# Output staging and turn loops of the four-engine recommender kernel: a single y buffer with one store semaphore, and the tile turns regrouped into one static first turn plus paired loops

A Trainium2 kernel in raw Bass, reviewed for correctness before it was run.

## The reference

~~~python
import numpy as np
import jax
import jax.numpy as jnp
def _softmax(x, axis=-1):
    return jax.nn.softmax(x, axis=axis)
def _gelu(x):
    return jax.nn.gelu(x, approximate=True)
def _silu(x):
    return jax.nn.silu(x)
def _sigmoid(x):
    return jax.nn.sigmoid(x)
def _layernorm(x, axis=-1, eps=1e-05):
    m = jnp.mean(x, axis=axis, keepdims=True)
    v = jnp.var(x, axis=axis, keepdims=True)
    return (x - m) / jnp.sqrt(v + eps)
def _scatter_add(tgt, idx, src, axis=0):
    return tgt.at[idx].add(src)
def _segment_sum(src, seg, n):
    return jax.ops.segment_sum(src, seg, n)
kernel_name = 'mk_rec_standalone_d1_rec_r8_857b22'
def setup_inputs(seed: int=0):
    np.random.seed(seed)
    _w = jnp.asarray
    def _rec_inputs():
        import jax
        import jax.numpy as jnp
        _rk = jax.random.key(seed)
        r_x = jnp.stack([jax.random.randint(jax.random.fold_in(jax.random.fold_in(_rk, 1), 0), (1024,), 8, 4992, jnp.int32), jax.random.randint(jax.random.fold_in(jax.random.fold_in(_rk, 1), 1), (1024,), 138, 40001, jnp.int32), jax.random.randint(jax.random.fold_in(jax.random.fold_in(_rk, 1), 2), (1024,), 9, 39986, jnp.int32), jax.random.randint(jax.random.fold_in(jax.random.fold_in(_rk, 1), 3), (1024,), 140, 39909, jnp.int32), jax.random.randint(jax.random.fold_in(jax.random.fold_in(_rk, 1), 4), (1024,), 46, 39997, jnp.int32), jax.random.randint(jax.random.fold_in(jax.random.fold_in(_rk, 1), 5), (1024,), 73, 39997, jnp.int32), jax.random.randint(jax.random.fold_in(jax.random.fold_in(_rk, 1), 6), (1024,), 49, 39958, jnp.int32), jax.random.randint(jax.random.fold_in(jax.random.fold_in(_rk, 1), 7), (1024,), 4, 39877, jnp.int32), jax.random.randint(jax.random.fold_in(jax.random.fold_in(_rk, 1), 8), (1024,), 36, 39950, jnp.int32), jax.random.randint(jax.random.fold_in(jax.random.fold_in(_rk, 1), 9), (1024,), 10, 39885, jnp.int32), jax.random.randint(jax.random.fold_in(jax.random.fold_in(_rk, 1), 10), (1024,), 24, 39999, jnp.int32), jax.random.randint(jax.random.fold_in(jax.random.fold_in(_rk, 1), 11), (1024,), 47, 39985, jnp.int32), jax.random.randint(jax.random.fold_in(jax.random.fold_in(_rk, 1), 12), (1024,), 60, 39917, jnp.int32), jax.random.randint(jax.random.fold_in(jax.random.fold_in(_rk, 1), 13), (1024,), 60, 39998, jnp.int32), jax.random.randint(jax.random.fold_in(jax.random.fold_in(_rk, 1), 14), (1024,), 14, 39940, jnp.int32), jax.random.randint(jax.random.fold_in(jax.random.fold_in(_rk, 1), 15), (1024,), 71, 39977, jnp.int32), jax.random.randint(jax.random.fold_in(jax.random.fold_in(_rk, 1), 16), (1024,), 103, 39989, jnp.int32), jax.random.randint(jax.random.fold_in(jax.random.fold_in(_rk, 1), 17), (1024,), 2, 39995, jnp.int32), jax.random.randint(jax.random.fold_in(jax.random.fold_in(_rk, 1), 18), (1024,), 94, 39954, jnp.int32), jax.random.randint(jax.random.fold_in(jax.random.fold_in(_rk, 1), 19), (1024,), 70, 39990, jnp.int32), jax.random.randint(jax.random.fold_in(jax.random.fold_in(_rk, 1), 20), (1024,), 27, 39993, jnp.int32), jax.random.randint(jax.random.fold_in(jax.random.fold_in(_rk, 1), 21), (1024,), 0, 39970, jnp.int32), jax.random.randint(jax.random.fold_in(jax.random.fold_in(_rk, 1), 22), (1024,), 94, 40001, jnp.int32), jax.random.randint(jax.random.fold_in(jax.random.fold_in(_rk, 1), 23), (1024,), 17, 39986, jnp.int32), jax.random.randint(jax.random.fold_in(jax.random.fold_in(_rk, 1), 24), (1024,), 38, 39995, jnp.int32), jax.random.randint(jax.random.fold_in(jax.random.fold_in(_rk, 1), 25), (1024,), 7, 40001, jnp.int32), jax.random.randint(jax.random.fold_in(jax.random.fold_in(_rk, 1), 26), (1024,), 18, 39962, jnp.int32), jax.random.randint(jax.random.fold_in(jax.random.fold_in(_rk, 1), 27), (1024,), 20, 39979, jnp.int32), jax.random.randint(jax.random.fold_in(jax.random.fold_in(_rk, 1), 28), (1024,), 11, 4998, jnp.int32), jax.random.randint(jax.random.fold_in(jax.random.fold_in(_rk, 1), 29), (1024,), 49, 39977, jnp.int32), jax.random.randint(jax.random.fold_in(jax.random.fold_in(_rk, 1), 30), (1024,), 3, 4991, jnp.int32), jax.random.randint(jax.random.fold_in(jax.random.fold_in(_rk, 1), 31), (1024,), 12, 39945, jnp.int32), jax.random.randint(jax.random.fold_in(jax.random.fold_in(_rk, 1), 32), (1024,), 47, 4995, jnp.int32), jax.random.randint(jax.random.fold_in(jax.random.fold_in(_rk, 1), 33), (1024,), 14, 39985, jnp.int32), jax.random.randint(jax.random.fold_in(jax.random.fold_in(_rk, 1), 34), (1024,), 165, 39881, jnp.int32), jax.random.randint(jax.random.fold_in(jax.random.fold_in(_rk, 1), 35), (1024,), 73, 39988, jnp.int32), jax.random.randint(jax.random.fold_in(jax.random.fold_in(_rk, 1), 36), (1024,), 22, 39949, jnp.int32), jax.random.randint(jax.random.fold_in(jax.random.fold_in(_rk, 1), 37), (1024,), 22, 39997, jnp.int32), jax.random.randint(jax.random.fold_in(jax.random.fold_in(_rk, 1), 38), (1024,), 15, 39877, jnp.int32), jax.random.randint(jax.random.fold_in(jax.random.fold_in(_rk, 1), 39), (1024,), 1, 39991, jnp.int32), jax.random.randint(jax.random.fold_in(jax.random.fold_in(_rk, 1), 40), (1024,), 70, 39853, jnp.int32), jax.random.randint(jax.random.fold_in(jax.random.fold_in(_rk, 1), 41), (1024,), 11, 4999, jnp.int32), jax.random.randint(jax.random.fold_in(jax.random.fold_in(_rk, 1), 42), (1024,), 164, 39998, jnp.int32), jax.random.randint(jax.random.fold_in(jax.random.fold_in(_rk, 1), 43), (1024,), 67, 39857, jnp.int32), jax.random.randint(jax.random.fold_in(jax.random.fold_in(_rk, 1), 44), (1024,), 7, 39999, jnp.int32), jax.random.randint(jax.random.fold_in(jax.random.fold_in(_rk, 1), 45), (1024,), 61, 39929, jnp.int32), jax.random.randint(jax.random.fold_in(jax.random.fold_in(_rk, 1), 46), (1024,), 0, 39986, jnp.int32), jax.random.randint(jax.random.fold_in(jax.random.fold_in(_rk, 1), 47), (1024,), 15, 4999, jnp.int32), jax.random.randint(jax.random.fold_in(jax.random.fold_in(_rk, 1), 48), (1024,), 80, 4989, jnp.int32), jax.random.randint(jax.random.fold_in(jax.random.fold_in(_rk, 1), 49), (1024,), 69, 39999, jnp.int32), jax.random.randint(jax.random.fold_in(jax.random.fold_in(_rk, 1), 50), (1024,), 113, 39998, jnp.int32), jax.random.randint(jax.random.fold_in(jax.random.fold_in(_rk, 1), 51), (1024,), 110, 39911, jnp.int32), jax.random.randint(jax.random.fold_in(jax.random.fold_in(_rk, 1), 52), (1024,), 36, 39989, jnp.int32), jax.random.randint(jax.random.fold_in(jax.random.fold_in(_rk, 1), 53), (1024,), 24, 39998, jnp.int32), jax.random.randint(jax.random.fold_in(jax.random.fold_in(_rk, 1), 54), (1024,), 25, 39946, jnp.int32), jax.random.randint(jax.random.fold_in(jax.random.fold_in(_rk, 1), 55), (1024,), 50, 40001, jnp.int32), jax.random.randint(jax.random.fold_in(jax.random.fold_in(_rk, 1), 56), (1024,), 42, 39958, jnp.int32), jax.random.randint(jax.random.fold_in(jax.random.fold_in(_rk, 1), 57), (1024,), 45, 39978, jnp.int32), jax.random.randint(jax.random.fold_in(jax.random.fold_in(_rk, 1), 58), (1024,), 49, 39983, jnp.int32), jax.random.randint(jax.random.fold_in(jax.random.fold_in(_rk, 1), 59), (1024,), 28, 39996, jnp.int32), jax.random.randint(jax.random.fold_in(jax.random.fold_in(_rk, 1), 60), (1024,), 30, 5000, jnp.int32), jax.random.randint(jax.random.fold_in(jax.random.fold_in(_rk, 1), 61), (1024,), 28, 39947, jnp.int32), jax.random.randint(jax.random.fold_in(jax.random.fold_in(_rk, 1), 62), (1024,), 24, 39973, jnp.int32), jax.random.randint(jax.random.fold_in(jax.random.fold_in(_rk, 1), 63), (1024,), 5, 39983, jnp.int32), jax.random.randint(jax.random.fold_in(jax.random.fold_in(_rk, 1), 64), (1024,), 12, 39940, jnp.int32), jax.random.randint(jax.random.fold_in(jax.random.fold_in(_rk, 1), 65), (1024,), 72, 39998, jnp.int32), jax.random.randint(jax.random.fold_in(jax.random.fold_in(_rk, 1), 66), (1024,), 10, 39991, jnp.int32), jax.random.randint(jax.random.fold_in(jax.random.fold_in(_rk, 1), 67), (1024,), 5, 4993, jnp.int32), jax.random.randint(jax.random.fold_in(jax.random.fold_in(_rk, 1), 68), (1024,), 3, 39993, jnp.int32), jax.random.randint(jax.random.fold_in(jax.random.fold_in(_rk, 1), 69), (1024,), 9, 39966, jnp.int32), jax.random.randint(jax.random.fold_in(jax.random.fold_in(_rk, 1), 70), (1024,), 35, 39986, jnp.int32), jax.random.randint(jax.random.fold_in(jax.random.fold_in(_rk, 1), 71), (1024,), 0, 39997, jnp.int32), jax.random.randint(jax.random.fold_in(jax.random.fold_in(_rk, 1), 72), (1024,), 10, 39951, jnp.int32), jax.random.randint(jax.random.fold_in(jax.random.fold_in(_rk, 1), 73), (1024,), 3, 4988, jnp.int32), jax.random.randint(jax.random.fold_in(jax.random.fold_in(_rk, 1), 74), (1024,), 13, 39857, jnp.int32), jax.random.randint(jax.random.fold_in(jax.random.fold_in(_rk, 1), 75), (1024,), 40, 39921, jnp.int32), jax.random.randint(jax.random.fold_in(jax.random.fold_in(_rk, 1), 76), (1024,), 17, 39957, jnp.int32), jax.random.randint(jax.random.fold_in(jax.random.fold_in(_rk, 1), 77), (1024,), 19, 39996, jnp.int32), jax.random.randint(jax.random.fold_in(jax.random.fold_in(_rk, 1), 78), (1024,), 32, 4996, jnp.int32), jax.random.randint(jax.random.fold_in(jax.random.fold_in(_rk, 1), 79), (1024,), 32, 39930, jnp.int32), jax.random.randint(jax.random.fold_in(jax.random.fold_in(_rk, 1), 80), (1024,), 78, 39980, jnp.int32), jax.random.randint(jax.random.fold_in(jax.random.fold_in(_rk, 1), 81), (1024,), 7, 39921, jnp.int32), jax.random.randint(jax.random.fold_in(jax.random.fold_in(_rk, 1), 82), (1024,), 39, 39957, jnp.int32), jax.random.randint(jax.random.fold_in(jax.random.fold_in(_rk, 1), 83), (1024,), 29, 39953, jnp.int32), jax.random.randint(jax.random.fold_in(jax.random.fold_in(_rk, 1), 84), (1024,), 2, 39861, jnp.int32), jax.random.randint(jax.random.fold_in(jax.random.fold_in(_rk, 1), 85), (1024,), 33, 39916, jnp.int32), jax.random.randint(jax.random.fold_in(jax.random.fold_in(_rk, 1), 86), (1024,), 76, 39910, jnp.int32), jax.random.randint(jax.random.fold_in(jax.random.fold_in(_rk, 1), 87), (1024,), 9, 39828, jnp.int32), jax.random.randint(jax.random.fold_in(jax.random.fold_in(_rk, 1), 88), (1024,), 74, 4998, jnp.int32), jax.random.randint(jax.random.fold_in(jax.random.fold_in(_rk, 1), 89), (1024,), 30, 4991, jnp.int32), jax.random.randint(jax.random.fold_in(jax.random.fold_in(_rk, 1), 90), (1024,), 82, 39965, jnp.int32), jax.random.randint(jax.random.fold_in(jax.random.fold_in(_rk, 1), 91), (1024,), 19, 39979, jnp.int32), jax.random.randint(jax.random.fold_in(jax.random.fold_in(_rk, 1), 92), (1024,), 17, 39999, jnp.int32), jax.random.randint(jax.random.fold_in(jax.random.fold_in(_rk, 1), 93), (1024,), 5, 39971, jnp.int32), jax.random.randint(jax.random.fold_in(jax.random.fold_in(_rk, 1), 94), (1024,), 39, 39930, jnp.int32), jax.random.randint(jax.random.fold_in(jax.random.fold_in(_rk, 1), 95), (1024,), 10, 40001, jnp.int32), jax.random.randint(jax.random.fold_in(jax.random.fold_in(_rk, 1), 96), (1024,), 77, 39930, jnp.int32), jax.random.randint(jax.random.fold_in(jax.random.fold_in(_rk, 1), 97), (1024,), 88, 39930, jnp.int32), jax.random.randint(jax.random.fold_in(jax.random.fold_in(_rk, 1), 98), (1024,), 0, 39969, jnp.int32), jax.random.randint(jax.random.fold_in(jax.random.fold_in(_rk, 1), 99), (1024,), 3, 39988, jnp.int32)], axis=1)
        return r_x
    r_x = _rec_inputs()
    def _L0_rec_setup():
        import jax, jax.numpy as jnp
        import numpy as np
        B, M, N, D, C = (1024, 100, 5000, 256, 625)
        key = jax.random.key(seed)
        ks = jax.random.split(key, 5)
        x = jax.random.randint(ks[0], (B, M), 0, N + 1)
        s1 = 1.0 / np.sqrt(N).astype(np.float32)
        W1 = jax.random.uniform(ks[1], (D, N), minval=-s1, maxval=s1, dtype=jnp.float32)
        b1 = jax.random.uniform(ks[2], (D,), minval=-s1, maxval=s1, dtype=jnp.float32)
        s2 = 1.0 / np.sqrt(D).astype(np.float32)
        W2 = jax.random.uniform(ks[3], (C, D), minval=-s2, maxval=s2, dtype=jnp.float32)
        b2 = jax.random.uniform(ks[4], (C,), minval=-s2, maxval=s2, dtype=jnp.float32)
        return {'x': x, 'W1': W1, 'b1': b1, 'W2': W2, 'b2': b2}
    _L0_rec_all = _L0_rec_setup()
    _L0_rec_in = {k: v for k, v in _L0_rec_all.items() if k in ('W1', 'b1', 'W2', 'b2')}
    del _L0_rec_all
    return {'r_x': r_x, 'L0_rec_W1': _L0_rec_in['W1'], 'L0_rec_b1': _L0_rec_in['b1'], 'L0_rec_W2': _L0_rec_in['W2'], 'L0_rec_b2': _L0_rec_in['b2']}
def reference(r_x, L0_rec_W1, L0_rec_b1, L0_rec_W2, L0_rec_b2):
    import jax
    import jax.numpy as jnp
    def _L0_rec_ref(x, W1, b1, W2, b2):
        import jax, jax.numpy as jnp
        import numpy as np
        B, M, N, D, C = (1024, 100, 5000, 256, 625)
        b, n = (x.shape[0], W1.shape[1])
        bipr = jnp.zeros((b, n + 1), jnp.float32)
        bipr = bipr.at[jnp.arange(b)[:, None], x].set(1.0)
        bipr = bipr[:, :-1]
        h = bipr @ W1.T + b1
        return h @ W2.T + b2
    y = _L0_rec_ref(r_x, L0_rec_W1, L0_rec_b1, L0_rec_W2, L0_rec_b2)
    return y
_drawn_inputs = setup_inputs
def setup_inputs(seed=0):
    import zlib
    import numpy as np
    out = dict(_drawn_inputs(seed))
    spreads = {}
    factors = {}
    for name, (base, spread) in spreads.items():
        noise = np.random.default_rng([zlib.crc32(name.encode()), seed]).standard_normal(out[name].shape)
        drawn = base * np.exp(spread * noise) if base else spread * noise
        out[name] = jnp.asarray(drawn.astype(out[name].dtype))
    for name, factor in factors.items():
        out[name] = (out[name] * factor).astype(out[name].dtype)
    return out
~~~

## The kernel before

This version passed the check below.

~~~python
import concourse.bass as bass
import concourse.mybir as mybir
from contextlib import ExitStack
BATCH, IDS, N_IDS, D, CLASSES = 1024, 100, 5000, 256, 625
P = 128
LO = 128
LO_BITS = 7
HI = -(-N_IDS // LO)
TILE = 128
TILES = BATCH // TILE
BANK = 512
D_HALVES = D // P
CUT = min(CLASSES, BANK)
HOT_ROWS = 32
HOT_SLOTS = 4
HOT_STEPS = TILE // HOT_ROWS
COUNT_ROWS = 16
COUNT_SLOTS = 2
COUNT_STEPS = TILE // COUNT_ROWS
ROWS_PER_BANK = COUNT_ROWS // 2
CHUNKS = 8
CHUNK_HI = HI // CHUNKS
STAGES = 2
HI_CUTS = [0, 4, 8, 13, 18, 23, 28, 34, 40]
assert HOT_STEPS == HOT_SLOTS and HI_CUTS[-1] == HI and len(HI_CUTS) == COUNT_STEPS + 1
assert CHUNK_HI * CHUNKS == HI and ROWS_PER_BANK * HI <= BANK
def recommender(nc, ids, w1, b1, w2, b2, out):
    f32, f32r, bf16, i32 = mybir.dt.float32, mybir.dt.float32r, mybir.dt.bfloat16, mybir.dt.int32
    ALU, ACT = mybir.AluOpType, mybir.ActivationFunctionType
    with ExitStack() as ctx:
        def sb(name, shape, dt):
            return ctx.enter_context(nc.sbuf_tensor(name, shape, dt))
        def sem(name):
            return ctx.enter_context(nc.semaphore(name))
        ids_i = sb("ids_i", [IDS, BATCH], i32)
        lows_i = sb("lows_i", [IDS, BATCH], i32)
        wrap = lows_i[:, :].bitcast(f32)
        lows = sb("lows", [IDS, BATCH, 2], bf16)
        highs = sb("highs", [IDS, BATCH, 2], bf16)
        digit = sb("digit", [P, LO], bf16)
        hot = sb("hot", [IDS, HOT_SLOTS, HOT_ROWS, LO + HI], bf16)
        bits = sb("bits", [P, 2, HI, TILE], f32r)
        w_stage = sb("w_stage", [P, STAGES, CHUNK_HI, D], f32)
        w_parts = sb("w_parts", [P, HI, 2, D], f32r)
        w2_s = sb("w2_s", [P, D_HALVES, CLASSES], f32)
        b1_s = sb("b1_s", [P, D_HALVES], f32)
        b2_s = sb("b2_s", [P, CLASSES], f32)
        ident = sb("ident", [P, P], f32)
        h_high = sb("h_high", [TILE, D], f32)
        h = sb("h", [TILE, D], f32)
        hT = sb("hT", [P, D_HALVES, TILE], f32)
        y = sb("y", [TILE, 2, CLASSES], f32)
        counts = ctx.enter_context(nc.psum_tensor("counts", [P, COUNT_SLOTS, 2, BANK], f32))
        acc = ctx.enter_context(nc.psum_tensor("acc", [TILE, 2, BANK], f32))
        fin = ctx.enter_context(nc.psum_tensor("fin", [P, 2 * BANK], f32))
        hT_psum = fin[:, BANK + 128:BANK + 128 + D].rearrange("p (c b) -> p c b", c=D_HALVES)
        ids_landed = sem("ids_landed")
        small_landed = sem("small_landed")
        w_landed = [sem(f"w_landed{s}") for s in range(STAGES)]
        const_made = sem("const_made")
        vec_chain = sem("vec_chain")
        digits_int = sem("digits_int")
        digits_ready = sem("digits_ready")
        w_high_ready = sem("w_high_ready")
        w_ready = sem("w_ready")
        hot_ready = sem("hot_ready")
        counted = sem("counted")
        bits_ready = sem("bits_ready")
        acc_ready = sem("acc_ready")
        h_high_ready = sem("h_high_ready")
        h_ready = sem("h_ready")
        hT_in_psum = sem("hT_in_psum")
        hT_ready = sem("hT_ready")
        fin_ready = sem("fin_ready")
        y_ready = sem("y_ready")
        y_stored = [sem(f"y_stored{s}") for s in range(2)]
        pieces = [(0, TILE), (TILE, BATCH)]
        def tile(pair, half):
            return pair * 2 + half
        block = ctx.enter_context(nc.Block())
        @block.sync
        def _(sp):
            sp.dma_start(ids_i[:, :], ids).then_inc(ids_landed, 16)
            for c in range(CHUNKS):
                if c >= STAGES:
                    sp.wait_ge(w_ready, c - STAGES + 1)
                sp.dma_start(w_stage[:, c % STAGES], w1[:, c * CHUNK_HI:(c + 1) * CHUNK_HI, :])\
                    .then_inc(w_landed[c % STAGES], 16)
            with sp.Fori(0, TILES // 2) as pair:
                for half in range(2):
                    sp.wait_ge(y_ready, tile(pair, half) + 1)
                    sp.dma_start(out[bass.ds(tile(pair, half) * TILE, TILE), :], y[:, half, :])\
                        .then_inc(y_stored[half], 16)
            for half in range(2):
                sp.wait_ge(y_stored[half], 16 * (TILES // 2))
        @block.gpsimd
        def _(pool):
            nc.gpsimd.iota(digit[:, :], pattern=[[1, LO]], base=0, channel_multiplier=0,
                           allow_small_or_imprecise_dtypes=True).then_inc(const_made, 1)
            nc.gpsimd.memset(ident[:, :], 0.0).then_inc(const_made, 1)
            pool.wait_ge(const_made, 2)
            nc.gpsimd.affine_select(out=ident[:, :], in_=ident[:, :], compare_op=ALU.not_equal, fill=1.0,
                                    base=0, pattern=[[-1, P]], channel_multiplier=1).then_inc(const_made, 1)
        @block.vector
        def _(dve):
            def cut(piece):
                lo, hi = pieces[piece]
                x, low = ids_i[:, lo:hi], lows_i[:, lo:hi]
                nc.vector.tensor_scalar(wrap[:, lo:hi], x, 0.0, float(N_IDS + 1), ALU.is_lt, ALU.mult)\
                    .then_inc(vec_chain, 1)
                dve.wait_ge(vec_chain, 3 * piece + 1)
                nc.vector.tensor_tensor(x, x, wrap[:, lo:hi], ALU.add).then_inc(vec_chain, 1)
                dve.wait_ge(vec_chain, 3 * piece + 2)
                nc.vector.tensor_scalar(low, x, LO - 1, None, ALU.bitwise_and).then_inc(vec_chain, 1)
                dve.wait_ge(vec_chain, 3 * piece + 3)
                nc.vector.tensor_scalar(x, x, LO_BITS, None, ALU.arith_shift_right).then_inc(digits_int, 1)
            def one_hot(t, step):
                rows = bass.ds(t * TILE + step * HOT_ROWS, HOT_ROWS)
                for digits, at, n in ((lows, 0, LO), (highs, LO, HI)):
                    last = nc.vector.tensor_tensor(
                        hot[:, step, :, at:at + n].rearrange("m b (v w) -> m b v w", w=2),
                        digits[:, rows, :].unsqueeze(2).broadcast_to([IDS, HOT_ROWS, n // 2, 2]),
                        digit[0:IDS, 0:n].rearrange("m (v w) -> m v w", w=2).unsqueeze(1)
                        .broadcast_to([IDS, HOT_ROWS, n // 2, 2]), ALU.is_equal)
                last.then_inc(hot_ready, 1)
            def one_hot_again(t, step):
                dve.wait_ge(counted, (t - 1) * COUNT_STEPS + (step + 1) * (COUNT_STEPS // HOT_STEPS))
                one_hot(t, step)
            def split_low(c):
                ks = slice(c * CHUNK_HI, (c + 1) * CHUNK_HI)
                dve.wait_ge(w_high_ready, c + 1)
                nc.vector.tensor_tensor(w_parts[:, ks, 1, :], w_stage[:, c % STAGES],
                                        w_parts[:, ks, 0, :].bitcast(f32), ALU.subtract).then_inc(w_ready, 1)
            def add_halves(pair, half):
                t = tile(pair, half)
                dve.wait_ge(h_high_ready, t + 1)
                dve.wait_ge(hT_in_psum, t)
                nc.vector.tensor_tensor(h[:, :], acc[:, half, D:2 * D], h_high[:, :], ALU.add)\
                    .then_inc(h_ready, 1)
            def finish(pair, half):
                dve.wait_ge(fin_ready, tile(pair, half) + 1)
                dve.wait_ge(y_stored[half], pair * 16)
                nc.vector.tensor_tensor(y[:, half, :], fin[:, 0:CLASSES], b2_s[:, :], ALU.add)\
                    .then_inc(y_ready, 1)
            def turn(pair, half, hots=True):
                add_halves(pair, half)
                for step in range(HOT_STEPS):
                    if hots:
                        one_hot_again(tile(pair, half) + 3, step)
                    if step == 1:
                        finish(pair, half)
            dve.wait_ge(ids_landed, 16)
            cut(0)
            dve.wait_ge(const_made, 1)
            dve.wait_ge(digits_ready, 1)
            one_hot(0, 0)
            one_hot(0, 1)
            cut(1)
            split_low(0)
            one_hot(0, 2)
            split_low(1)
            one_hot(0, 3)
            dve.wait_ge(digits_ready, 2)
            split_low(2)
            one_hot_again(1, 0)
            split_low(3)
            split_low(4)
            one_hot_again(1, 1)
            split_low(5)
            one_hot_again(1, 2)
            split_low(6)
            split_low(7)
            one_hot_again(1, 3)
            for step in range(HOT_STEPS):
                one_hot_again(2, step)
            dve.wait_ge(small_landed, 3 * 16)
            with dve.Fori(0, (TILES - 4) // 2) as pair:
                turn(pair, 0)
                turn(pair, 1)
            turn(TILES // 2 - 2, 0)
            turn(TILES // 2 - 2, 1, hots=False)
            turn(TILES // 2 - 1, 0, hots=False)
            turn(TILES // 2 - 1, 1, hots=False)
        @block.scalar
        def _(act):
            act.dma_start(w2_s[:, :, :], w2).then_inc(small_landed, 16)
            act.dma_start(b1_s[:, :], b1).then_inc(small_landed, 16)
            act.dma_start(b2_s[:, :], b2.broadcast_to([P, CLASSES])).then_inc(small_landed, 16)
            def widen(piece):
                lo, hi = pieces[piece]
                act.wait_ge(digits_int, piece + 1)
                for src, dst in ((lows_i, lows), (ids_i, highs)):
                    last = nc.scalar.activation(
                        dst[:, lo:hi, :], src[:, lo:hi].unsqueeze(2).broadcast_to([IDS, hi - lo, 2]), ACT.Copy)
                last.then_inc(digits_ready, 1)
            def split_high(c):
                act.wait_ge(w_landed[c % STAGES], 16 * (c // STAGES + 1))
                nc.scalar.activation(w_parts[:, c * CHUNK_HI:(c + 1) * CHUNK_HI, 0, :], w_stage[:, c % STAGES],
                                     ACT.Copy).then_inc(w_high_ready, 1)
            def to_bits(t, half, step, fresh=False):
                rows = bits[:, half, :, step * COUNT_ROWS:(step + 1) * COUNT_ROWS]
                act.wait_ge(counted, t * COUNT_STEPS + step + 1)
                if step == 0 and not fresh:
                    act.wait_ge(acc_ready, t - 1)
                nc.scalar.activation(
                    rows.rearrange("p k (x b) -> p x b k", x=2),
                    counts[:, step % COUNT_SLOTS, :, 0:ROWS_PER_BANK * HI]
                    .rearrange("p x (b k) -> p x b k", k=HI), ACT.Sign).then_inc(bits_ready, 1)
            def take_high(t, half):
                act.wait_ge(acc_ready, t + 1)
                act.wait_ge(h_ready, t)
                nc.scalar.activation(h_high[:, :], acc[:, half, 0:D], ACT.Copy).then_inc(h_high_ready, 1)
            def take_hT(t):
                act.wait_ge(hT_in_psum, t + 1)
                act.wait_ge(fin_ready, t)
                for c in range(D_HALVES):
                    last = nc.scalar.activation(hT[:, c, :], hT_psum[:, c, :], ACT.Identity, bias=b1_s[:, c:c + 1])
                last.then_inc(hT_ready, 1)
            def turn(pair, half, bits_too=True):
                t = tile(pair, half)
                take_high(t, half)
                for step in range(COUNT_STEPS):
                    if bits_too:
                        to_bits(t + 2, half, step)
                    if step == 1:
                        take_hT(t)
            widen(0)
            to_bits(0, 0, 0, fresh=True)
            to_bits(0, 0, 1, fresh=True)
            widen(1)
            split_high(0)
            to_bits(0, 0, 2, fresh=True)
            to_bits(0, 0, 3, fresh=True)
            split_high(1)
            for step in range(4, COUNT_STEPS):
                to_bits(0, 0, step, fresh=True)
            split_high(2)
            for step in range(COUNT_STEPS):
                if step + 3 < CHUNKS:
                    split_high(step + 3)
                to_bits(1, 1, step, fresh=True)
            act.wait_ge(small_landed, 3 * 16)
            with act.Fori(0, (TILES - 2) // 2) as pair:
                turn(pair, 0)
                turn(pair, 1)
            turn(TILES // 2 - 1, 0, bits_too=False)
            turn(TILES // 2 - 1, 1, bits_too=False)
        @block.tensor
        def _(pe):
            def count(t, step, first=False):
                if step % (HOT_ROWS // COUNT_ROWS) == 0:
                    pe.wait_ge(hot_ready, t * HOT_STEPS + step // (HOT_ROWS // COUNT_ROWS) + 1)
                if not (first and step < COUNT_SLOTS):
                    pe.wait_ge(bits_ready, t * COUNT_STEPS + step - COUNT_SLOTS + 1)
                for r in range(COUNT_ROWS):
                    row = step * COUNT_ROWS + r
                    digits = hot[:, row // HOT_ROWS, row % HOT_ROWS, :]
                    at = (r % ROWS_PER_BANK) * HI
                    last = nc.tensor.matmul(counts[:, step % COUNT_SLOTS, r // ROWS_PER_BANK, at:at + HI],
                                            digits[:, 0:LO], digits[:, LO:LO + HI], start=True, stop=True)
                last.then_inc(counted, 1)
            def first_layer(t, half, step, first=False):
                if step == 0:
                    pe.wait_ge(bits_ready, (t + 1) * COUNT_STEPS)
                    if not first:
                        pe.wait_ge(h_ready, t - 1)
                for k in range(HI_CUTS[step], HI_CUTS[step + 1]):
                    if first and k % CHUNK_HI == 0:
                        pe.wait_ge(w_ready, k // CHUNK_HI + 1)
                    last = nc.tensor.matmul(acc[:, half, :], bits[:, half, k, :],
                                            w_parts[:, k].rearrange("p x d -> p (x d)"),
                                            start=(k == 0), stop=(k == HI - 1))
                if step == COUNT_STEPS - 1:
                    last.then_inc(acc_ready, 1)
            def transpose_h(t):
                pe.wait_ge(h_ready, t + 1)
                for c in range(D_HALVES):
                    last = nc.tensor.transpose(hT_psum[:, c, :], h[:, c * P:(c + 1) * P], ident[:, :])
                last.then_inc(hT_in_psum, 1)
            def second_layer(t):
                pe.wait_ge(hT_ready, t + 1)
                pe.wait_ge(y_ready, t)
                for lo, hi in ((0, CUT), (CUT, CLASSES)):
                    for c in range(D_HALVES):
                        last = nc.tensor.matmul(fin[:, lo:hi], hT[:, c, :], w2_s[:, c, lo:hi],
                                                start=(c == 0), stop=(c == D_HALVES - 1))
                last.then_inc(fin_ready, 1)
            def turn(pair, half, count_too=True):
                t = tile(pair, half)
                for step in range(COUNT_STEPS):
                    if count_too:
                        count(t + 2, step)
                    first_layer(t + 1, 1 - half, step)
                    if step == 1:
                        transpose_h(t)
                    if step == 3:
                        second_layer(t)
            for step in range(COUNT_STEPS):
                count(0, step, first=True)
            for step in range(COUNT_STEPS):
                count(1, step)
                first_layer(0, 0, step, first=True)
            pe.wait_ge(const_made, 3)
            pe.wait_ge(small_landed, 3 * 16)
            with pe.Fori(0, (TILES - 2) // 2) as pair:
                turn(pair, 0)
                turn(pair, 1)
            turn(TILES // 2 - 1, 0, count_too=False)
            transpose_h(TILES - 1)
            second_layer(TILES - 1)
def kernel(r_x, L0_rec_W1, L0_rec_b1, L0_rec_W2, L0_rec_b2):
    import numpy as np
    import concourse.bacc as bacc
    from concourse.bass_utils import run_bass_kernel_spmd
    w1 = np.zeros((HI * LO, D), np.float32)
    w1[:N_IDS] = np.asarray(L0_rec_W1).T
    arrays = {
        "ids": np.ascontiguousarray(np.asarray(r_x).T),
        "w1": np.ascontiguousarray(w1.reshape(HI, LO, D).transpose(1, 0, 2)),
        "b1": np.ascontiguousarray(np.asarray(L0_rec_b1).reshape(D_HALVES, P).T),
        "w2": np.ascontiguousarray(np.asarray(L0_rec_W2).T.reshape(D_HALVES, P, CLASSES).transpose(1, 0, 2)),
        "b2": np.ascontiguousarray(np.asarray(L0_rec_b2).reshape(1, CLASSES)),
    }
    nc = bacc.Bacc("TRN2", target_bir_lowering=False, num_devices=1)
    drams = [nc.dram_tensor(name, a.shape, mybir.dt.from_np(a.dtype), kind="ExternalInput").ap()
             for name, a in arrays.items()]
    out = nc.dram_tensor("out", (BATCH, CLASSES), mybir.dt.float32, kind="ExternalOutput").ap()
    recommender(nc, *drams, out)
    return run_bass_kernel_spmd(nc, [arrays], core_ids=[0]).results[0]["out"]
~~~

## The change

The change keeps one `y` buffer and one `y_stored` semaphore in place of two of each, so the sync engine stores tiles in a simple loop over `t`. Tile 0 becomes a static turn on each compute engine, where waits for an earlier tile are left out. The looped turns run through a shared helper `turns`, which loops over pairs of an odd and an even tile and passes `t` directly. The arithmetic and the order of work on each engine stay the same.

~~~diff
--- before.py
+++ after.py
@@ -48,9 +48,9 @@
         ident = sb("ident", [P, P], f32)
         h_high = sb("h_high", [TILE, D], f32)
         h = sb("h", [TILE, D], f32)
         hT = sb("hT", [P, D_HALVES, TILE], f32)
-        y = sb("y", [TILE, 2, CLASSES], f32)
+        y = sb("y", [TILE, CLASSES], f32)
         counts = ctx.enter_context(nc.psum_tensor("counts", [P, COUNT_SLOTS, 2, BANK], f32))
         acc = ctx.enter_context(nc.psum_tensor("acc", [TILE, 2, BANK], f32))
         fin = ctx.enter_context(nc.psum_tensor("fin", [P, 2 * BANK], f32))
         hT_psum = fin[:, BANK + 128:BANK + 128 + D].rearrange("p (c b) -> p c b", c=D_HALVES)
@@ -72,12 +72,14 @@
         hT_in_psum = sem("hT_in_psum")
         hT_ready = sem("hT_ready")
         fin_ready = sem("fin_ready")
         y_ready = sem("y_ready")
-        y_stored = [sem(f"y_stored{s}") for s in range(2)]
+        y_stored = sem("y_stored")
         pieces = [(0, TILE), (TILE, BATCH)]
-        def tile(pair, half):
-            return pair * 2 + half
+        def turns(eng, first, last, turn, **how):
+            with eng.Fori(0, (last - first + 1) // 2) as pair:
+                turn(pair * 2 + first, 1, **how)
+                turn(pair * 2 + first + 1, 0, **how)
         block = ctx.enter_context(nc.Block())
         @block.sync
         def _(sp):
             sp.dma_start(ids_i[:, :], ids).then_inc(ids_landed, 16)
@@ -85,15 +87,12 @@
                 if c >= STAGES:
                     sp.wait_ge(w_ready, c - STAGES + 1)
                 sp.dma_start(w_stage[:, c % STAGES], w1[:, c * CHUNK_HI:(c + 1) * CHUNK_HI, :])\
                     .then_inc(w_landed[c % STAGES], 16)
-            with sp.Fori(0, TILES // 2) as pair:
-                for half in range(2):
-                    sp.wait_ge(y_ready, tile(pair, half) + 1)
-                    sp.dma_start(out[bass.ds(tile(pair, half) * TILE, TILE), :], y[:, half, :])\
-                        .then_inc(y_stored[half], 16)
-            for half in range(2):
-                sp.wait_ge(y_stored[half], 16 * (TILES // 2))
+            with sp.Fori(0, TILES) as t:
+                sp.wait_ge(y_ready, t + 1)
+                sp.dma_start(out[bass.ds(t * TILE, TILE), :], y[:, :]).then_inc(y_stored, 16)
+            sp.wait_ge(y_stored, 16 * TILES)
         @block.gpsimd
         def _(pool):
             nc.gpsimd.iota(digit[:, :], pattern=[[1, LO]], base=0, channel_multiplier=0,
                            allow_small_or_imprecise_dtypes=True).then_inc(const_made, 1)
@@ -130,26 +129,27 @@
                 ks = slice(c * CHUNK_HI, (c + 1) * CHUNK_HI)
                 dve.wait_ge(w_high_ready, c + 1)
                 nc.vector.tensor_tensor(w_parts[:, ks, 1, :], w_stage[:, c % STAGES],
                                         w_parts[:, ks, 0, :].bitcast(f32), ALU.subtract).then_inc(w_ready, 1)
-            def add_halves(pair, half):
-                t = tile(pair, half)
+            def add_halves(t, half, first):
                 dve.wait_ge(h_high_ready, t + 1)
-                dve.wait_ge(hT_in_psum, t)
+                if not first:
+                    dve.wait_ge(hT_in_psum, t)
                 nc.vector.tensor_tensor(h[:, :], acc[:, half, D:2 * D], h_high[:, :], ALU.add)\
                     .then_inc(h_ready, 1)
-            def finish(pair, half):
-                dve.wait_ge(fin_ready, tile(pair, half) + 1)
-                dve.wait_ge(y_stored[half], pair * 16)
-                nc.vector.tensor_tensor(y[:, half, :], fin[:, 0:CLASSES], b2_s[:, :], ALU.add)\
+            def finish(t, first):
+                dve.wait_ge(fin_ready, t + 1)
+                if not first:
+                    dve.wait_ge(y_stored, t * 16)
+                nc.vector.tensor_tensor(y[:, :], fin[:, 0:CLASSES], b2_s[:, :], ALU.add)\
                     .then_inc(y_ready, 1)
-            def turn(pair, half, hots=True):
-                add_halves(pair, half)
+            def turn(t, half, hots=True, first=False):
+                add_halves(t, half, first)
                 for step in range(HOT_STEPS):
                     if hots:
-                        one_hot_again(tile(pair, half) + 3, step)
+                        one_hot_again(t + 3, step)
                     if step == 1:
-                        finish(pair, half)
+                        finish(t, first)
             dve.wait_ge(ids_landed, 16)
             cut(0)
             dve.wait_ge(const_made, 1)
             dve.wait_ge(digits_ready, 1)
@@ -173,15 +173,12 @@
             one_hot_again(1, 3)
             for step in range(HOT_STEPS):
                 one_hot_again(2, step)
             dve.wait_ge(small_landed, 3 * 16)
-            with dve.Fori(0, (TILES - 4) // 2) as pair:
-                turn(pair, 0)
-                turn(pair, 1)
-            turn(TILES // 2 - 2, 0)
-            turn(TILES // 2 - 2, 1, hots=False)
-            turn(TILES // 2 - 1, 0, hots=False)
-            turn(TILES // 2 - 1, 1, hots=False)
+            turn(0, 0, first=True)
+            turns(dve, 1, TILES - 4, turn)
+            turns(dve, TILES - 3, TILES - 2, turn, hots=False)
+            turn(TILES - 1, 1, hots=False)
         @block.scalar
         def _(act):
             act.dma_start(w2_s[:, :, :], w2).then_inc(small_landed, 16)
             act.dma_start(b1_s[:, :], b1).then_inc(small_landed, 16)
@@ -205,26 +202,27 @@
                 nc.scalar.activation(
                     rows.rearrange("p k (x b) -> p x b k", x=2),
                     counts[:, step % COUNT_SLOTS, :, 0:ROWS_PER_BANK * HI]
                     .rearrange("p x (b k) -> p x b k", k=HI), ACT.Sign).then_inc(bits_ready, 1)
-            def take_high(t, half):
+            def take_high(t, half, first):
                 act.wait_ge(acc_ready, t + 1)
-                act.wait_ge(h_ready, t)
+                if not first:
+                    act.wait_ge(h_ready, t)
                 nc.scalar.activation(h_high[:, :], acc[:, half, 0:D], ACT.Copy).then_inc(h_high_ready, 1)
-            def take_hT(t):
+            def take_hT(t, first):
                 act.wait_ge(hT_in_psum, t + 1)
-                act.wait_ge(fin_ready, t)
+                if not first:
+                    act.wait_ge(fin_ready, t)
                 for c in range(D_HALVES):
                     last = nc.scalar.activation(hT[:, c, :], hT_psum[:, c, :], ACT.Identity, bias=b1_s[:, c:c + 1])
                 last.then_inc(hT_ready, 1)
-            def turn(pair, half, bits_too=True):
-                t = tile(pair, half)
-                take_high(t, half)
+            def turn(t, half, bits_too=True, first=False):
+                take_high(t, half, first)
                 for step in range(COUNT_STEPS):
                     if bits_too:
                         to_bits(t + 2, half, step)
                     if step == 1:
-                        take_hT(t)
+                        take_hT(t, first)
             widen(0)
             to_bits(0, 0, 0, fresh=True)
             to_bits(0, 0, 1, fresh=True)
             widen(1)
@@ -239,13 +237,13 @@
                 if step + 3 < CHUNKS:
                     split_high(step + 3)
                 to_bits(1, 1, step, fresh=True)
             act.wait_ge(small_landed, 3 * 16)
-            with act.Fori(0, (TILES - 2) // 2) as pair:
-                turn(pair, 0)
-                turn(pair, 1)
-            turn(TILES // 2 - 1, 0, bits_too=False)
-            turn(TILES // 2 - 1, 1, bits_too=False)
+            turn(0, 0, first=True)
+            turns(act, 1, TILES - 4, turn)
+            turn(TILES - 3, 1)
+            turn(TILES - 2, 0, bits_too=False)
+            turn(TILES - 1, 1, bits_too=False)
         @block.tensor
         def _(pe):
             def count(t, step, first=False):
                 if step % (HOT_ROWS // COUNT_ROWS) == 0:
@@ -258,12 +256,12 @@
                     at = (r % ROWS_PER_BANK) * HI
                     last = nc.tensor.matmul(counts[:, step % COUNT_SLOTS, r // ROWS_PER_BANK, at:at + HI],
                                             digits[:, 0:LO], digits[:, LO:LO + HI], start=True, stop=True)
                 last.then_inc(counted, 1)
-            def first_layer(t, half, step, first=False):
+            def first_layer(t, half, step, first=False, fresh=False):
                 if step == 0:
                     pe.wait_ge(bits_ready, (t + 1) * COUNT_STEPS)
-                    if not first:
+                    if not fresh:
                         pe.wait_ge(h_ready, t - 1)
                 for k in range(HI_CUTS[step], HI_CUTS[step + 1]):
                     if first and k % CHUNK_HI == 0:
                         pe.wait_ge(w_ready, k // CHUNK_HI + 1)
@@ -276,37 +274,37 @@
                 pe.wait_ge(h_ready, t + 1)
                 for c in range(D_HALVES):
                     last = nc.tensor.transpose(hT_psum[:, c, :], h[:, c * P:(c + 1) * P], ident[:, :])
                 last.then_inc(hT_in_psum, 1)
-            def second_layer(t):
+            def second_layer(t, first=False):
                 pe.wait_ge(hT_ready, t + 1)
-                pe.wait_ge(y_ready, t)
+                if not first:
+                    pe.wait_ge(y_ready, t)
                 for lo, hi in ((0, CUT), (CUT, CLASSES)):
                     for c in range(D_HALVES):
                         last = nc.tensor.matmul(fin[:, lo:hi], hT[:, c, :], w2_s[:, c, lo:hi],
                                                 start=(c == 0), stop=(c == D_HALVES - 1))
                 last.then_inc(fin_ready, 1)
-            def turn(pair, half, count_too=True):
-                t = tile(pair, half)
+            def turn(t, half, count_too=True, first=False):
                 for step in range(COUNT_STEPS):
                     if count_too:
                         count(t + 2, step)
-                    first_layer(t + 1, 1 - half, step)
+                    first_layer(t + 1, 1 - half, step, fresh=first)
                     if step == 1:
                         transpose_h(t)
                     if step == 3:
-                        second_layer(t)
+                        second_layer(t, first)
             for step in range(COUNT_STEPS):
                 count(0, step, first=True)
             for step in range(COUNT_STEPS):
                 count(1, step)
-                first_layer(0, 0, step, first=True)
+                first_layer(0, 0, step, first=True, fresh=True)
             pe.wait_ge(const_made, 3)
             pe.wait_ge(small_landed, 3 * 16)
-            with pe.Fori(0, (TILES - 2) // 2) as pair:
-                turn(pair, 0)
-                turn(pair, 1)
-            turn(TILES // 2 - 1, 0, count_too=False)
+            turn(0, 0, first=True)
+            turns(pe, 1, TILES - 4, turn)
+            turn(TILES - 3, 1)
+            turn(TILES - 2, 0, count_too=False)
             transpose_h(TILES - 1)
             second_layer(TILES - 1)
 def kernel(r_x, L0_rec_W1, L0_rec_b1, L0_rec_W2, L0_rec_b2):
     import numpy as np
~~~

## The check

The check is the build for the chip, then a run in the instruction-level simulator with its race detector on. The run must end, and the outputs must be finite and agree with the reference within bounds. The ways it can end:

A. it passes
B. a data race: two accesses to the same memory (SBUF, PSUM or DRAM) that nothing orders, a PSUM bank conflict among them
C. a semaphore race: a wait that different increments can meet, or an increment or clear that is not ordered with a wait and can change what the wait sees
D. deadlock or hang: instructions wait on each other for ever, whether the build finds the cycle, the simulator stops, or the run times out
E. NaN or inf turns up in an output or on the way
F. wrong values: finite, but they differ from the reference by more than the check allows
G. a read of memory that was never written or still holds another tile's data, or an access out of bounds
H. the build refuses the kernel: no space, an operand or instruction that the hardware rules do not allow, or a check of the builder such as low-precision accumulation
I. the chip stops the program with an error

## The review, before the run

**y and y_stored (the real change).** DVE writes `y` in `finish`; the SP store reads it.
- The read is ordered by `sp.wait_ge(y_ready, t + 1)`.
- The rewrite is ordered by `dve.wait_ge(y_stored, t * 16)`, which needs the full 16 from each of stores 0 to t-1.
- Store t is issued only after `finish(t)`, and `finish(t)` has already seen 16·t. Only one store is therefore in flight, and partial increments of two DMAs cannot mix on the shared semaphore.
- `finish(0)` skips the wait, and `y` is untouched then. The last DVE wait is 112, and SP's `wait_ge(y_stored, 16 * TILES)` is 128 = 8 × 16.
- No cycle arises: `finish(t)` needs store t-1, which needs only `y_ready` = t and the earlier weight loads. The `w_ready` increments for those loads are all in DVE's prologue.

**Trip counts.**
- DVE: turn 0; the loop `(4-1+1)//2` = 2 trips gives t = 1..4; the loop `(6-5+1)//2` = 1 trip gives 5 and 6; then 7. The one-hots are for t+3 = 3..7, and tiles 0..2 come from the prologue, so `hot_ready` ends at 32.
- ACT: 0, 1..4, 5, then 6 and 7 without bits. Bits are made for tiles 2..7 after 0 and 1, so `bits_ready` ends at 64.
- PE: 0, 1..4, 5, 6, then the tail for tile 7. Counts cover tiles 2..7, so `counted` ends at 64. `first_layer` covers 1..7 after the prologue's 0, so `acc_ready` ends at 8. `second_layer` runs 7 + 1 = 8 times.

**Parity.** `turns` starts at an odd tile and passes half 1, then 0. Turns 5 and 7 get 1 and turn 6 gets 0. PE's `1 - half` gives `first_layer(6, 0)` and `first_layer(7, 1)`, which matches the bits half that ACT wrote and the acc half that is read later.

**Dropped waits.** Each wait skipped with `first` or `fresh` had target 0 at t = 0 (`hT_in_psum`, `y_stored`, `h_ready`, `fin_ready`, `y_ready`). In `first_layer(1, 1, ..., fresh=True)` the skipped target was t - 1 = 0. The separate flag `first` still governs the `w_ready` waits. The prologue passes both flags, so tile 0 still waits for all eight chunks.

**acc.** `first_layer(t+1)` waits for `h_ready` >= t before it reuses the bank of tile t-1. ACT and DVE read the same bank in turn, ordered by `h_high_ready`.

**bits and hot.** `to_bits(t+2)` waits for `acc_ready` >= t+1. A one-hot slot waits for the two count steps of the previous tile that read it. Both are unchanged.

**fin and hT_psum in one bank.** Columns 512..624 of `fin` and 640..895 of `hT_psum` share a bank. `transpose_h(t+1)` needs `h_ready` = t+2, from `add_halves(t+1)`, which follows `finish(t)` in DVE's order. `second_layer` waits for `hT_ready` and `y_ready`. This protection relies on DVE order exactly as the passing version did, including adjacent turns without one-hots.

**h, h_high, hT.** They are guarded by `hT_in_psum`, `h_ready` and `fin_ready` with the same targets from t = 1 on.

**Indices.** The largest one-hot row is 7·128 + 96 + 32 = 1024. The largest output row end is also 1024. No call of the removed `tile` is left, and every changed signature matches its callers.

**Space and numerics.** SBUF shrinks by 2500 bytes per partition. PSUM, dtypes and arithmetic are unchanged.

**Least trusted.** The one-trip `Fori(0, 1)` on DVE, now the second loop on that engine, depends on the builder's handling of loop values. It carries only semaphore targets (from t = 5 and 6), and each loop has its own `pair`. The shared `y_stored` comes next, and the chain above closes it.

Chances: A 93%, B 2%, C 1.5%, D 1%, E 0.3%, F 0.7%, G 0.5%, H 0.8%, I 0.2%.
Forecast: A.

## The result

The version passed the check.

## Why

The riskiest place is the single `y` buffer with its single `y_stored` semaphore.
- SP waits with `sp.wait_ge(y_ready, t + 1)`, so store t is issued only after `finish(t)` has written `y`.
- DVE waits with `dve.wait_ge(y_stored, t * 16)` before it overwrites `y`. At that moment only stores 0 to t-1 can have been issued, so the semaphore can hold at most 16·t. The value is reached only when every one of them has landed.
- The Trainium skill, "DMA: Bandwidth & Descriptors", warns that two DMAs in flight on one semaphore can meet a wait with mixed partial counts. Here only one store is ever in flight.
- A slip that kept two `y` slots on the one semaphore, with a wait of `(t - 1) * 16`, would have let two stores be in flight and opened that hole (not run).

The shorter buffer adds no cycle. `finish(t)` waits for store t-1, and that store waits only for `y_ready` = t. SP reaches its loop after eight weight loads, the last of which needs `w_ready` = 6. All eight `split_low` calls stand before DVE's first turn.

The trip counts agree across the engines.
- DVE runs turn 0, then two trips for 1 to 4, one trip for 5 and 6, then 7.
- ACT and PE run 0, the same two trips, and then static turns. PE finishes tile 7 with `transpose_h(TILES - 1)` and `second_layer(TILES - 1)`.
- One-hots reach tile 7 from DVE's turn 4. Bits and counts reach tile 7 from turn 5 on ACT and PE.
- A loop bound short by a pair on one engine would leave another waiting for an increment that never comes (not run).

The parity holds because `turns` is only ever started at an odd tile and passes half 1 and then 0. PE computes `first_layer(t + 1, 1 - half, ...)`, so tile 2 goes to half 0, which is where `to_bits(2, 0, ...)` put its bits. With the two halves swapped in `turns`, turn 1 would have taken `acc` half 0, although tile 1 lies in half 1 (not run).

The dropped waits all had target 0 or below. `first` drops `hT_in_psum`, `y_stored`, `h_ready`, `fin_ready` and `y_ready` at t = 0. `fresh` drops `h_ready >= t - 1` in `first_layer` for tiles 0 and 1, where the target is -1 or 0. Splitting `fresh` from `first` keeps `if first and k % CHUNK_HI == 0` on the prologue call, so tile 0 still waits for each weight chunk. Without the `w_ready` waits there, tile 0's reads of `w_parts` would have rested on the `hot_ready` waits of `count(1, step)` together with DVE's order, in which each `split_low` that a step needs stands before the one-hot that the step waits for (not run).

The bank shared by `fin[:, 512:625]` and `hT_psum` keeps its old protection. `transpose_h(t+1)` waits for `h_ready` = t+2, which comes from `add_halves(t+1)`. In DVE order that stands after `finish(t)`, the last reader of `fin` for tile t. ACT's `take_hT(t+1)` comes later still, behind `hT_in_psum`.

The run shows a pass of the whole. It does not show which wait is indispensable, since no run with a wait removed is shown. Nor does it show what the single buffer costs in time, or whether a static wait for 0 would have been accepted.

## On a chip

A simulator pass leaves open the real timing of the stores, but the skill's DMA page says the full 16 means all data has landed, and the code never has two stores in flight on `y_stored`. The order of DVE's `finish(t)` before `add_halves(t+1)`, on which the shared `fin` bank rests, is supported by the skill's statement that the VectorE queue is strict FIFO. Nothing shown is a run on a chip.

## The review in hindsight

The review forecast a pass and was right. The step that decided it was the argument that `finish(t)` "has already seen 16·t" before store t can be issued, so "only one store is therefore in flight". That closes the merged semaphore with numbers instead of by analogy with the version before.

The second sound step was to follow each half through `1 - half` after the loops were moved to start at an odd tile. The third was to check that every dropped wait had target 0 and that the `w_ready` waits stayed under their own flag.

The `counts` PSUM slots are not named among the buffers. Their guard, `pe.wait_ge(bits_ready, t * COUNT_STEPS + step - COUNT_SLOTS + 1)`, is unchanged and takes the same tile numbers, so the gap cost nothing. The place given the least trust, the one-trip `Fori` on DVE, proved harmless.

## What to carry to other kernels

When two buffers and two DMA semaphores become one, check that the writer's wait equals 16 times the number of transfers that can have been issued by then; only then does the full count prove that all have landed. When a loop is peeled by one turn, recompute the slot parity on every engine and match the tile ranges between engines. For each wait that the peeled turn leaves out, confirm that its target was zero or below, and that the same flag does not also switch off a wait whose target is above zero.
